# A change to a kernel

A Trainium2 kernel in Tile. Each change is traced through the code before it is run; then its result is given, and at the end why.

## The inputs

From the reference program:

~~~python
kernel_name = 'mk_adaln_d1_jaxref_r8_b2aa2c'
~~~

The reference program's inputs, by name, type and shape:

~~~text
L0_attn_x: float32 [32, 256, 128]
L0_attn_W_qkv: float32 [3072, 128]
L0_attn_b_qkv: float32 [3072]
L0_attn_W_o: float32 [128, 1024]
L0_attn_b_o: float32 [128]
L0_ffn_gate_weight: float32 [32, 128]
L0_ffn_gate_bias: float32 [32]
L0_ffn_w_gate: float32 [32, 128, 64]
L0_ffn_w_up: float32 [32, 128, 64]
L0_ffn_w_down: float32 [32, 64, 128]
L0_ffn_shared_w_gate: float32 [128, 64]
L0_ffn_shared_w_up: float32 [128, 64]
L0_ffn_shared_w_down: float32 [64, 128]
L0_ffn_anchor_w_gate: float32 [16, 128, 32]
L0_ffn_anchor_w_up: float32 [16, 128, 32]
L0_ffn_anchor_w_down: float32 [16, 32, 128]
L0_c: float32 [32, 128]
L0_wmod: float32 [128, 768]
~~~

## The kernel

This version passes the check below. Parts that the changes do not touch are left out, as marked.

~~~python
from contextlib import ExitStack
import concourse.bass as bass
import concourse.tile as tile
from concourse import mybir
from concourse._compat import with_exitstack
from concourse.masks import make_identity
F32 = mybir.dt.float32
U32 = mybir.dt.uint32
AF = mybir.ActivationFunctionType
ALU = mybir.AluOpType
AX = mybir.AxisListType
PSUM = bass.MemoryType.PSUM
DRAM = bass.MemoryType.DRAM
P = 128
B, S, D = 32, 256, 128
H, DH = 16, 64
E, EI = 32, 64
NG = 4
# ... lines 19 to 21 left out
SI = 64
CH = 512
NT = CH // P
BPC = CH // S
NCH = B * S // CH
NP = H // 2
NE = E * EI // P
NA = L * LI // P
LN_EPS = 1e-5
RMS_EPS = 1.1920929e-07
BIG = 1e30
# ... lines 33 to 42 stand in the diff
    tc: tile.TileContext,
    x: bass.AP,
    w_qkv: bass.AP,
    b_qk: bass.AP,
# ... lines 47 to 49 left out
    gate_w: bass.AP,
    gate_b: bass.AP,
# ... lines 52 to 63 left out
):
    nc = tc.nc
    x_v = x.rearrange("(c i p) d -> c p i d", p=P, i=NT)
    out_v = out.rearrange("(c i p) d -> c p i d", p=P, i=NT)
    const = ctx.enter_context(tc.tile_pool(name="const", bufs=1))
# ... lines 69 to 74 stand in the diff
        t = early.tile(shape, F32, tag=name, name=name)
        eng.dma_start(out=t, in_=src)
        return t
    ct_sb = load("ct_sb", [P, B], c_t, nc.sync)
    wmod_sb = load("wmod_sb", [P, 6 * D], wmod, nc.sync)
    wqkv_sb = load("wqkv_sb", [P, 3, H * DH], w_qkv.rearrange("c m f -> m c f"), nc.scalar)
    bqk_sb = load("bqk_sb", [P, 2, NP], b_qk.rearrange("c p t -> p c t"), nc.scalar)
    bv_sb = load("bv_sb", [P, H * DH], b_v.partition_broadcast(P), nc.scalar)
    bo_sb = load("bo_sb", [B, D], b_o.partition_broadcast(B), nc.scalar)
    wo_sb = load("wo_sb", [P, NP, D], w_o.rearrange("(t p) m -> p t m", p=P), nc.scalar)
    gw_sb = load("gw_sb", [P, E], gate_w, nc.scalar)
    gb_sb = load("gb_sb", [P, E], gate_b.partition_broadcast(P), nc.scalar)
    wd_sb = wpool.tile([P, NE, D], F32, tag="wd_sb", name="wd_sb")
    ad_sb = wpool.tile([P, NA, D], F32, tag="ad_sb", name="ad_sb")
    sg_sb = wpool.tile([P, SI], F32, tag="sg_sb", name="sg_sb")
    su_sb = wpool.tile([P, SI], F32, tag="su_sb", name="su_sb")
    sd_sb = wpool.tile([P, D], F32, tag="sd_sb", name="sd_sb")
    def late_loads():
        nc.sync.dma_start(out=wd_sb, in_=w_down.rearrange("(k p) m -> p k m", p=P))
        nc.sync.dma_start(out=ad_sb, in_=an_down.rearrange("(k p) m -> p k m", p=P))
        nc.sync.dma_start(out=sg_sb, in_=sh_gate)
        nc.sync.dma_start(out=su_sb, in_=sh_up)
        for h in range(P // SI):
            nc.sync.dma_start(out=sd_sb[h * SI : (h + 1) * SI], in_=sh_down)
    ident = const.tile([P, P], F32, tag="ident", name="ident")
# ... lines 100 to 102 left out
    for blk in (0, 2):
        nc.gpsimd.affine_select(
# ... lines 105 to 108 left out
            base=0,
            pattern=[[1, P]],
            channel_multiplier=-1,
        )
    mask = mask.rearrange("p a b -> p (a b)")
    before = const.tile([P, NG, NG], F32, tag="before", name="before")
# ... lines 115 to 121 left out
    nc.gpsimd.affine_select(
        out=behind, in_=behind, compare_op=ALU.is_ge, fill=1.0, base=0,
        pattern=[[-1, P]], channel_multiplier=1,
# ... lines 125 to 127 left out
    first = const.tile([P, 1], F32, tag="first", name="first")
    nc.gpsimd.memset(first, 0.0)
    nc.gpsimd.memset(first[0:1], 1.0)
    row_of = const.tile([P, NT], F32, tag="row_of", name="row_of")
    nc.gpsimd.iota(
        row_of, pattern=[[1, NT]], base=B * S, channel_multiplier=NT,
        allow_small_or_imprecise_dtypes=True,
    )
    tile_no = const.tile([P, LISTS, 1], F32, tag="tile_no", name="tile_no")
    nc.gpsimd.iota(
# ... lines 138 to 146 stand in the diff
    nc.gpsimd.iota(
        origin, pattern=[[SPAN, NG]], base=0, channel_multiplier=0,
        allow_small_or_imprecise_dtypes=True,
    )
    rows_d = dram.tile([NG * SPAN + CH, ROW], F32, tag="rows_d", name="rows_d")
    blank = early.tile([P, NT, ROW], F32, tag="blank", name="blank")
    nc.gpsimd.memset(blank, 0.0)
    for g in range(NG):
        nc.gpsimd.memset(blank[:, :, D + (g + 1) * GW - 1 : D + (g + 1) * GW], NOWHERE)
    BLANKS = (NG * SPAN + CH) // CH
# ... lines 157 to 163 left out
    gate_dram = dram.tile([B, D], F32, tag="gate_dram", name="gate_dram")
    with tc.tile_pool(name="mod", bufs=1) as mp, tc.tile_pool(
        name="mod_ps", bufs=1, space=PSUM
    ) as mps:
# ... lines 168 to 181 left out
        for n, dst in ((0, mod[:, 4, :]), (1, gbm)):
            g, neg, sgn = (
                mp.tile([B, D], F32, tag=f"{k}{n}", name=f"{k}_{n}") for k in ("g", "neg", "sgn")
# ... lines 185 to 189 left out
            nc.vector.tensor_scalar(sgn, g, 0.0, 2.0, ALU.is_ge, ALU.mult)
            nc.vector.tensor_scalar_add(sgn, sgn, -1.0)
            nc.vector.tensor_mul(dst, sgn, neg)
        nc.vector.tensor_mul(mod[:, 5, :], mod[:, 4, :], bo_sb)
        nc.sync.dma_start(out=mod_dram[:, 4:6], in_=mod[:, 4:6])
        nc.sync.dma_start(out=gate_dram, in_=gbm)
    x1_all, h2_all = [], []
# ... lines 197 to 220 stand in the diff
        ps_wo = actx.enter_context(tc.tile_pool(name="ps_wo", bufs=1, space=PSUM))
        chunk = [{} for _ in range(NCH)]
        step_of = {}
        TPB = NT // BPC
        def by_batch(row):
            return row.unsqueeze(2).to_broadcast([P, BPC, TPB, D])
        def tokens(t):
            return t.rearrange("p (b i) d -> p b i d", b=BPC)
        def rsqrt(src, eps, name):
            e = small.tile([P, NT], F32, tag="rs_in", name=f"{name}_in")
            nc.gpsimd.tensor_scalar_add(e, src, eps)
# ... lines 232 to 256 left out
        def modulated(dst, h, mb):
            for out_, op, j in ((h, ALU.mult, 1), (dst, ALU.add, 0)):
                for b in range(BPC):
                    part = slice(b * TPB, (b + 1) * TPB)
                    nc.gpsimd.tensor_tensor(
                        out_[:, part, :], h[:, part, :],
                        mb[:, b, j, :].unsqueeze(1).to_broadcast([P, TPB, D]), op,
                    )
        def transposed(src, name):
            pt = ps_mm.tile([P, CH], F32, tag="mm", name=name)
            for i in range(NT):
# ... lines 268 to 274 stand in the diff
                .partition_broadcast(P),
            )
            return mb
        def load_x(c):
            xt = xin.tile([P, NT, D], F32, tag="xt", name=f"xt_{c}")
            nc.sync.dma_start(out=xt, in_=x_v[c])
            chunk[c].update(x=xt)
        def load_mod1(c):
            chunk[c]["mb"] = batch_rows(c, 0, "mb")
# ... lines 284 to 291 left out
        def norm1_squares(c, half):
            if half == 0:
                chunk[c]["ss"] = small.tile([P, NT], F32, tag="ss", name=f"ss_{c}")
            for i in range(half * NT // 2, (half + 1) * NT // 2):
                sq = ln.tile([P, D], F32, tag="sq", name=f"sq_{c}_{i}")
# ... lines 297 to 299 left out
        def norm1_scale(c):
            h = chunk[c]["h"]
            ms = small.tile([P, NT], F32, tag="ms", name=f"ms_{c}")
            nc.gpsimd.tensor_scalar_mul(ms, chunk[c].pop("ss"), 1.0 / D)
            r = rsqrt(ms, RMS_EPS, f"rms_{c}")
# ... lines 305 to 311 stand in the diff
            c, j = divmod(h2, 2)
            if i == 0:
                step_of["v", h2] = vp.tile([P, NT, CH], F32, tag="vt", name=f"v_{c}_{j}")
            pv = ps_mm.tile([P, CH], F32, tag="mm", name=f"pv_{c}_{j}_{i}")
# ... lines 316 to 327 left out
            pq = ps_mm.tile([P, CH], F32, tag="mm", name=f"pq_{s}")
# ... lines 329 to 338 left out
            pk = ps_mm.tile([P, CH], F32, tag="mm", name=f"pk_{s}")
# ... lines 340 to 347 left out
        def score_products(s):
            q, k = step_of.pop(("q", s)), step_of.pop(("k", s))
            ps = []
            for b in range(BPC):
                o = b * S
                pb = [
                    ps_sc.tile([P, 3 * P], F32, tag="sc", name=f"psc_{s}_{b}_{h}")
# ... lines 355 to 372 left out
        def lowest(s, b, h):
            ps, mn = step_of["ps", s][b][h], step_of["mn", s]
# ... lines 375 to 397 left out
        def scaled_values(s):
            c, t = divmod(s, NP)
            vt, rc = step_of["v", s // HALF], step_of.pop(("rc", s))
            vs = vsp.tile([P, BPC * 2, 2, DH], F32, tag="vs", name=f"vs_{s}")
# ... lines 402 to 412 left out
        def weighted_sums(s):
            vs, es = step_of.pop(("vs", s)), step_of.pop(("e", s))
            pav = ps_av.tile([P, CH], F32, tag="av", name=f"pav_{s}")
# ... lines 416 to 432 left out
        def project(s):
            c, t = divmod(s, NP)
            if t == 0:
                chunk[c]["po"] = ps_wo.tile([P, NT, D], F32, tag="po", name=f"po_{c}")
# ... lines 437 to 468 left out
        def norm2_modulate(c):
            rows = rowp.tile([P, NT, ROW], F32, tag="rows", name=f"rows_{c}")
            modulated(rows[:, :, 0:D], chunk[c].pop("xh"), chunk[c].pop("mb2"))
            chunk[c]["rows"] = rows
        def norm2_turn(c):
            nc.scalar.copy(h2_all[c], transposed(chunk[c]["rows"][:, :, 0:D], f"pth_{c}"))
        def t_(shape, tag, c, dt=F32):
            return rt.tile([P, *shape], dt, tag=tag, name=f"{tag}_{c}")
        def route_logits(c):
            h2 = h2_all[c]
            pl = ps_mm.tile([P, NT, E], F32, tag="mm", name=f"pl_{c}")
            for i in range(NT):
# ... lines 481 to 494 stand in the diff
            nc.vector.tensor_add(sc, chunk[c]["sig"], gb_sb.unsqueeze(1).to_broadcast([P, NT, E]))
            scg = sc.rearrange("p t (g e) -> p (t g) e", g=NG)
            n = EPG // 2
            hi, lo = t_([NT * NG, n], "hi0", c), t_([NT * NG, n], "lo0", c)
# ... lines 499 to 501 left out
        def route_merge(c, n):
            hi, lo = chunk[c]["hi"], chunk[c]["lo"]
            hi2, lo2 = t_([NT * NG, n], f"hi{n}", c), t_([NT * NG, n], f"lo{n}", c)
            mid = t_([NT * NG, n], f"mid{n}", c)
# ... lines 506 to 552 left out
        def route_ranks(c):
            cnt, gm = counts.pop(c), chunk[c]["gm"]
            pr = ps_mm.tile([P, NT + 1, NG], F32, tag="mm", name=f"pr_{c}")
# ... lines 556 to 560 left out
                pr[:, 0:NT, :].rearrange("p i g -> p (i g)"), behind,
                gm.rearrange("p i g -> p (i g)"), start=False, stop=True,
            )
            at = t_([NT + 1, NG], "at", c)
# ... lines 565 to 572 stand in the diff
            hi = t_([NT, NG], "at_hi", c)
            ab = t_([2, NT], "ab", c)
            at = at[:, 0:NT, :]
            nc.vector.tensor_tensor(at, at, gm, ALU.mult)
            nc.vector.tensor_tensor(hi, at, gp, ALU.subtract)
            nc.vector.tensor_reduce(ab[:, 0, :], hi, AX.X, ALU.min)
            nc.vector.tensor_reduce(ab[:, 1, :], at, AX.X, ALU.max)
            ix = rt.tile([P, 2, NT], U32, tag="ix", name=f"ix_{c}", bufs=2)
            nc.vector.tensor_copy(ix, ab)
            nc.vector.tensor_tensor(
                at, at, ab[:, 0, :].unsqueeze(2).to_broadcast([P, NT, NG]), ALU.is_equal
# ... lines 584 to 626 left out
        def route_write(c):
            w, ws, one = (chunk[c].pop(k) for k in ("w", "ws", "one"))
            meta = chunk[c]["rows"][:, :, D:].rearrange("p i (g w) -> p i g w", w=GW)
# ... lines 630 to 635 left out
            pair = one.rearrange("p t (g l e) -> p t g l e", g=NG, e=2)
# ... lines 637 to 639 left out
        def route_send(c, n):
            rows, ix = chunk[c]["rows"], chunk[c]["ix"]
            i, k = divmod(n, 2)
            sent = nc.gpsimd.indirect_dma_start(
                out=rows_d[:, :],
                out_offset=bass.IndirectOffsetOnAxis(ap=ix[:, k, i : i + 1], axis=0),
                in_=rows[:, i, :],
                in_offset=None,
                bounds_check=NG * SPAN - 1,
                oob_is_err=False,
# ... lines 650 to 680 stand in the diff
            (-15, END, load_mod1),
            (-14, MID, norm1_moments),
            (-13, MID, norm1_aggregate),
            (-12, END, norm1_normalize),
            (-11, END, norm1_modulate),
            (-10, END, lambda c: norm1_squares(c, 0)),
            (-9, END, lambda c: norm1_squares(c, 1)),
            (-8, END, norm1_scale),
            (-5, END, norm1_turn),
            (7, END, load_mods),
# ... lines 691 to 705 left out
            (23, END, route_counts),
            (23, MID, route_top),
            (24, TOP, lambda c: route_marks(c, 6)),
            (24, END, route_ranks),
            (24, MID, lambda c: route_marks(c, 1)),
            (25, TOP, route_weights),
            (26, TOP, route_place),
            (26, END, route_write),
            *(
                (at, END, lambda c, n=n: route_send(c, n))
# ... lines 716 to 721 stand in the diff
                portions.setdefault(c * NP + at, []).append((where, portion, c))
        def deal(s, where):
# ... lines 724 to 729 stand in the diff
            for where in (TOP, MID, END):
                deal(at, where)
        for i in range(NT):
            values(0, i)()
        for s in range(2):
# ... lines 735 to 742 stand in the diff
                write_blank(i)
            ahead = s + 2 < NS
            deal(s, TOP)
            if s < NS:
# ... lines 747 to 751 left out
            if 1 <= s <= NS:
# ... lines 753 to 762 left out
            if s < NS:
# ... lines 764 to 767 left out
            deal(s, MID)
            if s // HALF + 1 < 2 * NCH:
                values(s // HALF + 1, s % HALF)()
# ... lines 771 to 851 stand in the diff
                    out=w[:, 0:KU, :].rearrange("p k f -> p (k f)"),
                    in_=src[:, bass.ds(g * (KU * P), KU * P)],
                )
                nc.sync.dma_start(out=w[:, KU, :], in_=srca[:, bass.ds(g * P, P)])
# ... lines 856 to 866 stand in the diff
            nc.vector.tensor_reduce(m, mm.rearrange("p i g w -> p i w g"), AX.X, ALU.add)
            ix = mp.tile([P, NT], U32, tag="ix", name=f"iy_{j}", bufs=5)
            nc.vector.tensor_copy(ix, m[:, :, GW - 1])
            t.update(m=m, ix=ix)
# ... lines 871 to 880 stand in the diff
            bt = bcp.tile([P, KU + 1, CH], F32, tag="bt", name=f"bt_{j}")
            for q in range(2):
                nc.sync.dma_start(
                    out=bt[q * EI : (q + 1) * EI, 0:KU, :],
                    in_=cd[q * KU : (q + 1) * KU].partition_broadcast(EI),
                )
            for q in range(NG):
                nc.sync.dma_start(
                    out=bt[q * LI : (q + 1) * LI, KU, :],
                    in_=cd[2 * KU + q].partition_broadcast(LI),
                )
            t["bt"] = bt
# ... lines 893 to 907 stand in the diff
            nc.scalar.activation(a, pg, AF.Silu)
            nc.vector.tensor_mul(a, a, pu)
            nc.vector.tensor_mul(a, a, t["bt"][:, k, :])
# ... lines 911 to 919 stand in the diff
                else ad_sb.rearrange("p k d -> p (k d)")[:, bass.ds(t["g"] * D, D)]
            )
            for i in range(NT):
                nc.tensor.matmul(
                    t["py"][:, i, :], a[:, i * P : (i + 1) * P], w,
                    start=k == 0 and i == 0, stop=k == KU and i == NT - 1,
                )
        def send(j):
            t = T[j]
            y = yp.tile([P, NT, D], F32, tag="y", name=f"y_{j}")
            nc.scalar.copy(y, t.pop("py"))
            ix = t.pop("ix")
            for i in range(NT):
                sent = nc.gpsimd.indirect_dma_start(
                    out=y_d[:, :],
                    out_offset=bass.IndirectOffsetOnAxis(ap=ix[:, i : i + 1], axis=0),
                    in_=y[:, i, :],
                    in_offset=None,
                    bounds_check=2 * B * S - 1,
# ... lines 939 to 965 stand in the diff
                if prev is not None:
                    down(*prev)
                    if prev[1] == KU:
# ... lines 969 to 1004 stand in the diff
    import concourse.tile as _tile
    from concourse import mybir as _mybir
    from concourse.bass_utils import run_bass_kernel_spmd as _run
    def get(name):
        return _np.asarray(inputs["L0_" + name])
    b_qkv = get("attn_b_qkv").reshape(H * DH, 3).T
    host = {
        "x": get("attn_x").reshape(B * S, D),
        "w_qkv": get("attn_W_qkv").reshape(H * DH, 3, D).transpose(1, 2, 0),
        "b_qk": b_qkv[0:2].reshape(2, NP, P).transpose(0, 2, 1),
# ... lines 1015 to 1033 left out
    for name, a in host.items():
        a = _np.ascontiguousarray(a)
        arrays[f"in_{name}_dram"] = a
        args.append(
            nc.dram_tensor(
# ... lines 1039 to 1041 left out
    args.append(nc.dram_tensor("out_0_dram", (B * S, D), F32, kind="ExternalOutput").ap())
# ... lines 1043 to 1046 left out
~~~

## The check

Each version is built for the chip and then run in the instruction-level simulator with its race detector on. The run must end, and the outputs must be finite and agree with the reference within bounds. A version can fail by a data race, a semaphore race, a deadlock, NaN or inf, wrong values, a read of memory that it has not written, or a refusal by the build. The simulator fills memory that was never written with NaN and refuses most reads of bytes that still belong to an earlier tile. Tile gives a tile its slot at its first write; tiles of one tag take their slots in the order in which the code first writes them, while other ready work may be reordered; a deadlock over slots is found when the kernel is built.

## Change 1, to the kernel above

~~~diff
--- before.py
+++ after.py
@@ -33,10 +33,14 @@
 FILL = 2e30
 MARK = 3e30
 LISTS = 2 * B * S // CH + NG - 1
+EARLY = 6
+FIRST = 2 * (EARLY + 1) - (NG - 1)
+LEVELS = (6, 8, 10, 12, 14, 15)
 SPAN = B * S + CH
 GW = EPG + L // NG + 1
 ROW = D + NG * GW
 NOWHERE = 4.0 * B * S
+MAXT = B * S // CH
 @with_exitstack
 def adaln_block_kernel(
     ctx: ExitStack,
@@ -69,6 +73,12 @@
     wpool = ctx.enter_context(tc.tile_pool(name="weights", bufs=1))
     keep = ctx.enter_context(tc.tile_pool(name="keep", bufs=1))
     dram = ctx.enter_context(tc.tile_pool(name="scratch", bufs=1, space=DRAM))
+    xin = ctx.enter_context(tc.tile_pool(name="xin", bufs=4))
+    nin = ctx.enter_context(tc.tile_pool(name="nin", bufs=1))
+    ln = ctx.enter_context(tc.tile_pool(name="ln", bufs=1))
+    small = ctx.enter_context(tc.tile_pool(name="small", bufs=2))
+    rt = ctx.enter_context(tc.tile_pool(name="route", bufs=1))
+    rowp = ctx.enter_context(tc.tile_pool(name="rows", bufs=3))
     until_experts = ctx.enter_context(ExitStack())
     early = until_experts.enter_context(tc.tile_pool(name="early", bufs=1))
     def load(name, shape, src, eng):
@@ -138,9 +148,9 @@
         tile_no, pattern=[[1, LISTS], [0, 1]], base=0, channel_multiplier=0,
         allow_small_or_imprecise_dtypes=True,
     )
-    fulls = const.tile([P, 1, B * S // CH], F32, tag="fulls", name="fulls")
+    fulls = const.tile([P, 1, MAXT + 1], F32, tag="fulls", name="fulls")
     nc.gpsimd.iota(
-        fulls, pattern=[[0, 1], [CH, B * S // CH]], base=0, channel_multiplier=0,
+        fulls, pattern=[[0, 1], [CH, MAXT + 1]], base=0, channel_multiplier=0,
         allow_small_or_imprecise_dtypes=True,
     )
     origin = const.tile([P, NG], F32, tag="origin", name="origin")
@@ -197,24 +207,19 @@
     for c in range(NCH):
         x1_all.append(keep.tile([P, NT, D], F32, tag=f"x1_{c}", name=f"x1_{c}"))
         h2_all.append(keep.tile([P, CH], F32, tag=f"h2_{c}", name=f"h2_{c}"))
-    total = const.tile([P, NG], F32, tag="total", name="total")
     NS = NCH * NP
     LAG = 2
     HALF = NP // 2
+    kept = const.tile([P, len(LEVELS), NG], F32, tag="kept", name="kept")
     with ExitStack() as actx:
         actx.enter_context(tc.manual_schedule())
-        xin = actx.enter_context(tc.tile_pool(name="xin", bufs=4))
-        nin = actx.enter_context(tc.tile_pool(name="nin", bufs=2))
-        ln = actx.enter_context(tc.tile_pool(name="ln", bufs=1))
-        small = actx.enter_context(tc.tile_pool(name="small", bufs=2))
-        rt = actx.enter_context(tc.tile_pool(name="route", bufs=1))
-        qk = actx.enter_context(tc.tile_pool(name="qk", bufs=3))
-        vp = actx.enter_context(tc.tile_pool(name="v", bufs=2))
-        sp = actx.enter_context(tc.tile_pool(name="s", bufs=4 * (LAG + 1)))
-        st = actx.enter_context(tc.tile_pool(name="st", bufs=LAG + 2))
-        vsp = actx.enter_context(tc.tile_pool(name="vs", bufs=2))
-        zp = actx.enter_context(tc.tile_pool(name="z", bufs=2))
-        rowp = actx.enter_context(tc.tile_pool(name="rows", bufs=3))
+        nt_pool = until_experts.enter_context(tc.tile_pool(name="n_t", bufs=2))
+        qk = until_experts.enter_context(tc.tile_pool(name="qk", bufs=3))
+        vp = until_experts.enter_context(tc.tile_pool(name="v", bufs=2))
+        st = until_experts.enter_context(tc.tile_pool(name="st", bufs=LAG + 2))
+        vsp = until_experts.enter_context(tc.tile_pool(name="vs", bufs=2))
+        zp = until_experts.enter_context(tc.tile_pool(name="z", bufs=2))
+        sp = until_experts.enter_context(tc.tile_pool(name="s", bufs=4 * (LAG + 1)))
         ps_sc = actx.enter_context(tc.tile_pool(name="ps_sc", bufs=4, space=PSUM))
         ps_mm = actx.enter_context(tc.tile_pool(name="ps_mm", bufs=2, space=PSUM))
         ps_av = actx.enter_context(tc.tile_pool(name="ps_av", bufs=1, space=PSUM))
@@ -268,7 +273,7 @@
                 nc.tensor.transpose(pt[:, i * P : (i + 1) * P], src[:, i, :], ident)
             return pt
         def batch_rows(c, first_row, tag):
-            mb = nin.tile([P, BPC, 2, D], F32, tag=tag, name=f"{tag}_{c}", bufs=1)
+            mb = nin.tile([P, BPC, 2, D], F32, tag=tag, name=f"{tag}_{c}")
             nc.sync.dma_start(
                 out=mb,
                 in_=mod_dram[c * BPC : (c + 1) * BPC, first_row : first_row + 2]
@@ -305,7 +310,7 @@
             for i in range(NT):
                 nc.gpsimd.tensor_scalar_mul(h[:, i, :], h[:, i, :], r[:, i : i + 1])
         def norm1_turn(c):
-            n_t = nin.tile([P, CH], F32, tag="n_t", name=f"n_t_{c}")
+            n_t = nt_pool.tile([P, CH], F32, tag="n_t", name=f"n_t_{c}")
             nc.scalar.copy(n_t, transposed(chunk[c].pop("h"), f"ptn_{c}"))
             chunk[c]["n"] = n_t
         def values(h2, i):
@@ -481,14 +486,12 @@
                 nc.tensor.matmul(
                     pl[:, i, :], h2[:, i * P : (i + 1) * P], gw_sb, start=True, stop=True
                 )
-            ex = t_([NT, E], "ex", c)
-            nc.scalar.activation(ex, pl, AF.Exp, scale=-1.0)
-            chunk[c]["ex"] = ex
+            th = t_([NT, E], "th", c)
+            nc.scalar.activation(th, pl, AF.Tanh, scale=0.5)
+            chunk[c]["th"] = th
         def route_sigmoid(c):
-            ex = chunk[c].pop("ex")
-            nc.vector.tensor_scalar_add(ex, ex, 1.0)
             sig = t_([NT, E], "sig", c)
-            nc.vector.reciprocal(sig, ex)
+            nc.vector.tensor_scalar(sig, chunk[c].pop("th"), 0.5, 0.5, ALU.mult, ALU.add)
             chunk[c]["sig"] = sig
         def route_pairs(c):
             sc = t_([NT, E], "scb", c)
@@ -565,8 +568,10 @@
             nc.scalar.copy(at, pr)
             if c + 1 < NCH:
                 nc.gpsimd.tensor_scalar_mul(new_counts(c + 1)[:, 0, :], at[:, NT, :], first)
-            else:
-                nc.gpsimd.tensor_tensor(total, at[:, NT, :], origin, ALU.subtract)
+            if c in LEVELS:
+                nc.gpsimd.tensor_tensor(
+                    kept[:, LEVELS.index(c), :], at[:, NT, :], origin, ALU.subtract
+                )
             chunk[c]["at"] = at
         def route_place(c):
             gm, gp, at = (chunk[c].pop(k) for k in ("gm", "gp", "at"))
@@ -650,31 +655,11 @@
             )
             tc.declare_no_dep(sent.ins, group="rows", reason="each row is written once")
             tc.add_to_no_dep_group("rows", sent.ins)
-        def shared(n):
-            cs = 2 * n, 2 * n + 1
-            pg, pu = (ps_sc.tile([P, CH], F32, tag="sc", name=f"{k}_{n}") for k in ("sg", "su"))
-            for ps, w in ((pg, sg_sb), (pu, su_sb)):
-                for h, c in enumerate(cs):
-                    nc.tensor.matmul(
-                        ps[h * SI : (h + 1) * SI], w, h2_all[c], start=True, stop=True
-                    )
-            a = sp.tile([P, CH], F32, tag="e", name=f"sa_{n}")
-            nc.scalar.activation(a, pg, AF.Silu)
-            nc.vector.tensor_mul(a, a, pu)
-            py = [ps_sc.tile([P, NT, D], F32, tag="sc", name=f"sy_{c}") for c in cs]
-            for i in range(NT):
-                for h in range(2):
-                    nc.tensor.matmul(
-                        py[h][:, i, :],
-                        a[h * SI : (h + 1) * SI, i * P : (i + 1) * P],
-                        sd_sb[h * SI : (h + 1) * SI],
-                        start=True,
-                        stop=True,
-                    )
-            for h, c in enumerate(cs):
-                (nc.scalar.copy, nc.vector.tensor_copy)[h](
-                    h2_all[c], py[h].rearrange("p i d -> p (i d)")
-                )
+            if c > EARLY:
+                tc.declare_no_dep(
+                    sent.ins, group="first tiles", reason="they hold rows of earlier chunks"
+                )
+                tc.add_to_no_dep_group("late rows", sent.ins)
         TOP, MID, END = range(3)
         table = [
             (-15, END, load_x),
@@ -716,6 +701,131 @@
                 for n, at in enumerate((27, 27, 27, 27, 28, 29, 29, 30))
             ),
         ]
+        def k_(shape, tag, dt=F32):
+            return const.tile([P, *shape], dt, tag=tag, name=tag)
+        def i_(tag, pattern, base=0):
+            t = k_([n for _, n in pattern], tag)
+            nc.gpsimd.iota(
+                t, pattern=pattern, base=base, channel_multiplier=0,
+                allow_small_or_imprecise_dtypes=True,
+            )
+            return t
+        full, taken = k_([1, NG], "full"), k_([1, NG], "taken")
+        opened = k_([len(LEVELS), NG], "opened")
+        def wide(tag, name, n, k):
+            t = rt.tile([P, (LISTS - FIRST) * len(LEVELS) * NG], F32, tag=f"seg_{tag}", name=name)
+            return t[:, 0 : n * k].rearrange("p (n k) -> p n k", k=k)
+        def count_tiles(out_, counts_, at_least):
+            n = counts_.shape[1]
+            cmp = wide("in", f"cmp_{at_least}", n * NG, MAXT)
+            bound = fulls[:, :, 1:] if at_least else fulls[:, :, 0:MAXT]
+            nc.vector.tensor_tensor(
+                cmp, counts_.rearrange("p l g -> p (l g)").unsqueeze(2)
+                .to_broadcast([P, n * NG, MAXT]),
+                bound.to_broadcast([P, n * NG, MAXT]), ALU.is_ge if at_least else ALU.is_gt,
+            )
+            nc.vector.tensor_reduce(out_.rearrange("p l g -> p (l g)"), cmp, AX.X, ALU.add)
+        def sums_before(n_tiles, name):
+            K = n_tiles.shape[1]
+            ends = [rt.tile([P, 1, 32], F32, tag=f"ends{i}", name=f"{name}_{i}") for i in range(2)]
+            nc.vector.tensor_copy(ends[0][:, 0, 0:K], n_tiles)
+            d = 1
+            while d < K:
+                a, b = ends
+                nc.vector.tensor_copy(b[:, :, 0:d], a[:, :, 0:d])
+                nc.vector.tensor_add(b[:, :, d:K], a[:, :, d:K], a[:, :, 0 : K - d])
+                ends = [b, a]
+                d *= 2
+            begin = ends[1]
+            nc.vector.tensor_sub(begin[:, 0, 0:K], ends[0][:, 0, 0:K], n_tiles)
+            return begin[:, :, 0:K], ends[0][:, :, 0:K]
+        class Tiles:
+            def __init__(self, n, segments, name):
+                self.n, self.K, self.name = n, segments, name
+                self.count, self.row = k_([segments], f"{name}_n"), k_([segments], f"{name}_r")
+                self.where = k_([2, n], f"{name}_where")
+                self.table = k_([2, n], f"{name}_table", U32)
+                self.mine = k_([n, NG], f"{name}_mine")
+            def steps(self):
+                n, K, name = self.n, self.K, self.name
+                box = {}
+                def a():
+                    box["begin"], box["end"] = sums_before(self.count, name)
+                def b():
+                    begin, end = box["begin"], box["end"]
+                    no = tile_no[:, 0:n, :].to_broadcast([P, n, K])
+                    box["in"] = wide("in", f"{name}_in", n, K)
+                    box["ge"] = wide("ge", f"{name}_ge", n, K)
+                    nc.vector.tensor_tensor(box["in"], no, begin.to_broadcast([P, n, K]), ALU.is_ge)
+                    nc.vector.tensor_tensor(box["ge"], no, end.to_broadcast([P, n, K]), ALU.is_ge)
+                def c():
+                    nc.vector.tensor_sub(box["in"], box["in"], box["ge"])
+                    nc.vector.scalar_tensor_tensor(
+                        box["begin"][:, 0, :], box["begin"][:, 0, :], -float(CH), self.row,
+                        ALU.mult, ALU.add,
+                    )
+                def d():
+                    nc.vector.tensor_tensor(
+                        box["ge"], box["in"], box["begin"].to_broadcast([P, n, K]), ALU.mult
+                    )
+                    nc.vector.tensor_reduce(self.where[:, 1, :], box["ge"], AX.X, ALU.add)
+                def e():
+                    nc.vector.tensor_tensor(
+                        box["ge"].rearrange("p n (l g) -> p n l g", g=NG),
+                        box["in"].rearrange("p n (l g) -> p n l g", g=NG),
+                        tile_no[:, 0:NG, 0].unsqueeze(1).unsqueeze(2)
+                        .to_broadcast([P, n, K // NG, NG]),
+                        ALU.mult,
+                    )
+                    nc.vector.tensor_reduce(self.where[:, 0, :], box["ge"], AX.X, ALU.add)
+                def f():
+                    no = tile_no[:, 0:n, 0]
+                    w = self.where[:, 1, :]
+                    nc.vector.scalar_tensor_tensor(w, no, float(CH), w, ALU.mult, ALU.add)
+                    past = rt.tile([P, n], F32, tag="seg_past", name=f"{name}_past")
+                    nc.vector.tensor_tensor(
+                        past, no, box["end"][:, 0, K - 1 : K].to_broadcast([P, n]), ALU.is_ge
+                    )
+                    blank_ = rt.tile([P, n], F32, tag="seg_blank", name=f"{name}_blank")
+                    nc.vector.tensor_scalar(
+                        blank_, no, -float(CH), float(NG * SPAN), ALU.mult, ALU.add
+                    )
+                    nc.vector.tensor_mul(blank_, blank_, past)
+                    nc.vector.tensor_add(w, w, blank_)
+                def g():
+                    nc.vector.tensor_copy(self.table, self.where)
+                    nc.vector.tensor_tensor(
+                        self.mine,
+                        self.where[:, 0, :].unsqueeze(2).to_broadcast([P, n, NG]),
+                        tile_no[:, 0:NG, 0].unsqueeze(1).to_broadcast([P, n, NG]),
+                        ALU.is_equal,
+                    )
+                return [a, b, c, d, e, f, g]
+        first_tiles = Tiles(FIRST, NG, "ft")
+        other_tiles = Tiles(LISTS - FIRST, len(LEVELS) * NG, "ot")
+        def open_first():
+            count_tiles(full, kept[:, 0:1, :], True)
+            nc.vector.tensor_copy(first_tiles.count, full[:, 0, :])
+            nc.vector.tensor_copy(first_tiles.row, origin)
+        def count_taken():
+            begin, _ = sums_before(full[:, 0, :], "tk")
+            nc.vector.tensor_scalar(
+                taken, begin, -1.0, float(FIRST), ALU.mult, ALU.add
+            )
+            nc.vector.tensor_scalar_max(taken, taken, 0.0)
+            nc.vector.tensor_tensor(taken, taken, full, ALU.min)
+        def open_others():
+            count_tiles(opened, kept, False)
+            n = other_tiles.count.rearrange("p (l g) -> p l g", g=NG)
+            r = other_tiles.row.rearrange("p (l g) -> p l g", g=NG)
+            nc.vector.tensor_sub(n[:, 0:1], opened[:, 0:1], taken)
+            nc.vector.tensor_sub(n[:, 1:], opened[:, 1:], opened[:, 0:-1])
+            nc.vector.tensor_copy(r[:, 0:1], taken)
+            nc.vector.tensor_copy(r[:, 1:], opened[:, 0:-1])
+            nc.vector.scalar_tensor_tensor(
+                r, r, float(CH), origin.unsqueeze(1).to_broadcast([P, len(LEVELS), NG]),
+                ALU.mult, ALU.add,
+            )
         portions = {}
         for c in range(NCH):
             for at, where, portion in table:
@@ -724,6 +834,8 @@
             for w, portion, c in portions.get(s, []):
                 if w == where:
                     portion(c)
+        for n, portion in enumerate([open_first, count_taken, *first_tiles.steps()]):
+            portions.setdefault((EARLY + 4) * NP + n, []).append((END, lambda c, p=portion: p(), 0))
         nc.gpsimd.memset(new_counts(0), 0.0)
         nc.gpsimd.tensor_scalar_mul(counts[0][:, 0, :], origin, first)
         for at in range(min(portions), 0):
@@ -735,8 +847,7 @@
             query_product(s)()
             key_product(s)()
         blanks = list(range(BLANKS))
-        last = max(portions)
-        for s in range(last + 1):
+        for s in range(NS + LAG + 1):
             if s == NP + 1:
                 late_loads()
             for i in blanks[s * 5 : s * 5 + 5]:
@@ -771,81 +882,38 @@
             if LAG < s <= NS + LAG:
                 project(s - LAG - 1)
             deal(s, END)
-            if s > last - NCH // 2:
-                shared(s - last + NCH // 2 - 1)
-    until_experts.close()
-    with ExitStack() as bctx:
-        bctx.enter_context(tc.manual_schedule())
-        tab = bctx.enter_context(tc.tile_pool(name="table", bufs=1))
-        rwp = bctx.enter_context(tc.tile_pool(name="rw", bufs=4))
-        wp = bctx.enter_context(tc.tile_pool(name="gw", bufs=4))
-        mp = bctx.enter_context(tc.tile_pool(name="meta", bufs=3))
-        bcp = bctx.enter_context(tc.tile_pool(name="bc", bufs=3))
-        hid = bctx.enter_context(tc.tile_pool(name="hid", bufs=3))
-        yp = bctx.enter_context(tc.tile_pool(name="y", bufs=3))
-        fin = bctx.enter_context(tc.tile_pool(name="fin", bufs=4))
-        cwd = bctx.enter_context(tc.tile_pool(name="cwd", bufs=3, space=DRAM))
-        ps_g = bctx.enter_context(tc.tile_pool(name="ps_g", bufs=2, space=PSUM))
-        ps_u = bctx.enter_context(tc.tile_pool(name="ps_u", bufs=2, space=PSUM))
-        ps_y = bctx.enter_context(tc.tile_pool(name="ps_y", bufs=2, space=PSUM))
-        ps_t = bctx.enter_context(tc.tile_pool(name="ps_t", bufs=2, space=PSUM))
+        until_experts.close()
+        rwp = actx.enter_context(tc.tile_pool(name="rw", bufs=4, reuse_waits="tile"))
+        wp = actx.enter_context(tc.tile_pool(name="gw", bufs=3, reuse_waits="tile"))
+        mp = actx.enter_context(tc.tile_pool(name="meta", bufs=3, reuse_waits="tile"))
+        bcp = actx.enter_context(tc.tile_pool(name="bc", bufs=3, reuse_waits="tile"))
+        yp = actx.enter_context(tc.tile_pool(name="y", bufs=3, reuse_waits="tile"))
+        fin = actx.enter_context(tc.tile_pool(name="fin", bufs=3, reuse_waits="tile"))
+        hid = actx.enter_context(tc.tile_pool(name="hid", bufs=3, reuse_waits="tile"))
+        cwd = actx.enter_context(tc.tile_pool(name="cwd", bufs=3, space=DRAM))
         y_d = dram.tile([2 * B * S, D], F32, tag="y_d", name="y_d")
-        gate = tab.tile([P, B, D], F32, tag="gate", name="gate")
-        nc.sync.dma_start(out=gate, in_=gate_dram.partition_broadcast(P))
-        def tt(shape, tag, dt=F32):
-            return tab.tile([P, *shape], dt, tag=tag, name=tag)
-        MAXT = B * S // CH
-        full = tt([NG, MAXT], "full")
-        nc.vector.tensor_tensor(
-            full, total.unsqueeze(2).to_broadcast([P, NG, MAXT]),
-            fulls.to_broadcast([P, NG, MAXT]), ALU.is_gt,
-        )
-        tiles = tt([NG], "tiles")
-        nc.vector.tensor_reduce(tiles, full, AX.X, ALU.add)
-        ends = tt([1, NG], "ends")
-        upto = tt([NG, NG], "upto")
-        nc.vector.tensor_tensor(
-            upto, before, tiles.unsqueeze(1).to_broadcast([P, NG, NG]), ALU.mult
-        )
-        nc.vector.tensor_reduce(ends[:, 0, :], upto, AX.X, ALU.add)
-        nc.vector.tensor_add(ends[:, 0, :], ends[:, 0, :], tiles)
-        skip = tt([1, NG], "skip")
-        nc.vector.tensor_scalar(
-            skip[:, 0, :], tiles, -float(CH), float(SPAN), ALU.mult, ALU.add
-        )
-        past = tt([LISTS, NG], "past")
-        nc.vector.tensor_tensor(
-            past, tile_no.to_broadcast([P, LISTS, NG]), ends.to_broadcast([P, LISTS, NG]), ALU.is_ge
-        )
-        where = tt([2, LISTS], "where")
-        nc.vector.tensor_reduce(where[:, 0, :], past, AX.X, ALU.add)
-        nc.vector.tensor_scalar_min(where[:, 0, :], where[:, 0, :], float(NG - 1))
-        nc.vector.tensor_tensor(past, past, skip.to_broadcast([P, LISTS, NG]), ALU.mult)
-        nc.vector.tensor_reduce(where[:, 1, :], past, AX.X, ALU.add)
-        nc.vector.scalar_tensor_tensor(
-            where[:, 1, :], tile_no[:, :, 0], float(CH), where[:, 1, :], ALU.mult, ALU.add
-        )
-        nc.vector.tensor_scalar_min(where[:, 1, :], where[:, 1, :], float(NG * SPAN))
-        table = tt([2, LISTS], "table", U32)
-        nc.vector.tensor_copy(table, where)
-        mine = tt([LISTS, NG], "mine")
-        nc.vector.tensor_tensor(
-            mine,
-            where[:, 0, :].unsqueeze(2).to_broadcast([P, LISTS, NG]),
-            tile_no[:, 0:NG, 0].unsqueeze(1).to_broadcast([P, LISTS, NG]),
-            ALU.is_equal,
-        )
         KU = EPG * EI // P
         T = [{} for _ in range(LISTS)]
-        def fetch(j):
+        for j in range(LISTS):
+            T[j]["of"] = (first_tiles, j) if j < FIRST else (other_tiles, j - FIRST)
+        def fetch_rows(j):
             t = T[j]
-            g = nc.sync.value_load(table[0:1, 0, j : j + 1], min_val=0, max_val=NG - 1)
-            r = nc.sync.value_load(table[0:1, 1, j : j + 1], min_val=0, max_val=NG * SPAN)
+            of, n = t["of"]
+            t["g_sp"] = nc.sync.value_load(of.table[0:1, 0, n : n + 1], min_val=0, max_val=NG - 1)
+            r = nc.sync.value_load(of.table[0:1, 1, n : n + 1], min_val=0, max_val=NG * SPAN)
             t["rw"] = rwp.tile([P, NT, ROW], F32, tag="rw", name=f"rw_{j}")
-            nc.sync.dma_start(
+            got = nc.sync.dma_start(
                 out=t["rw"],
                 in_=rows_d[bass.ds(r, CH), :].rearrange("(p i) f -> p i f", i=NT),
             )
+            if j < FIRST:
+                tc.declare_no_dep(
+                    got.ins, group="late rows", reason="this tile holds rows of earlier chunks"
+                )
+                tc.add_to_no_dep_group("first tiles", got.ins)
+        def fetch_weights(j):
+            t = T[j]
+            g = t.pop("g_sp")
             for key, src, srca in (("wg", w_gate, an_gate), ("wu", w_up, an_up)):
                 w = wp.tile([P, KU + 1, P], F32, tag=key, name=f"{key}_{j}")
                 nc.sync.dma_start(
@@ -856,11 +924,12 @@
                 t[key] = w
         def weights_mine(j):
             t = T[j]
+            of, n = t["of"]
             mm = mp.tile([P, NT, NG, GW], F32, tag="mm", name=f"mm_{j}", bufs=1)
             nc.vector.tensor_tensor(
                 mm,
                 t["rw"][:, :, D:].rearrange("p i (g w) -> p i g w", w=GW),
-                mine[:, j, :].unsqueeze(1).unsqueeze(3).to_broadcast([P, NT, NG, GW]),
+                of.mine[:, n, :].unsqueeze(1).unsqueeze(3).to_broadcast([P, NT, NG, GW]),
                 ALU.mult,
             )
             m = mp.tile([P, NT, GW], F32, tag="m", name=f"m_{j}")
@@ -871,10 +940,10 @@
         def weights_turn(j):
             t = T[j]
             m = t.pop("m")
-            pc = ps_t.tile([GW - 1, CH], F32, tag="t", name=f"pc_{j}")
+            pc = ps_mm.tile([GW - 1, CH], F32, tag="mm", name=f"pc_{j}")
             for i in range(NT):
                 nc.tensor.transpose(pc[:, i * P : (i + 1) * P], m[:, i, 0 : GW - 1], ident)
-            cwt = mp.tile([GW - 1, CH], F32, tag="cwt", name=f"cwt_{j}")
+            cwt = mp.tile([GW - 1, CH], F32, tag="cwt", name=f"cwt_{j}", bufs=2)
             nc.scalar.copy(cwt, pc)
             cd = cwd.tile([GW - 1, CH], F32, tag="cd", name=f"cd_{j}")
             nc.sync.dma_start(out=cd, in_=cwt)
@@ -893,15 +962,16 @@
         def rows_turn(j):
             t = T[j]
             rw = t.pop("rw")
-            ph = ps_t.tile([P, CH], F32, tag="t", name=f"ph_{j}")
+            ph = ps_mm.tile([P, CH], F32, tag="mm", name=f"ph_{j}")
             for i in range(NT):
                 nc.tensor.transpose(ph[:, i * P : (i + 1) * P], rw[:, i, 0:D], ident)
             t["h"] = mp.tile([P, CH], F32, tag="h", name=f"h_{j}", bufs=2)
             nc.scalar.copy(t["h"], ph)
         def up(j, k):
             t = T[j]
-            pg = ps_g.tile([P, CH], F32, tag="pg", name=f"pg_{j}_{k}")
-            pu = ps_u.tile([P, CH], F32, tag="pu", name=f"pu_{j}_{k}")
+            pg, pu = (
+                ps_sc.tile([P, CH], F32, tag="sc", name=f"{n}_{j}_{k}") for n in ("pg", "pu")
+            )
             nc.tensor.matmul(pg, t["wg"][:, k, :], t["h"], start=True, stop=True)
             nc.tensor.matmul(pu, t["wu"][:, k, :], t["h"], start=True, stop=True)
             a = hid.tile([P, CH], F32, tag="a", name=f"a_{j}_{k}")
@@ -911,9 +981,16 @@
             return a
         def down(j, k, a):
             t = T[j]
+            of, n = t["of"]
             if k == 0:
-                t["g"] = nc.tensor.value_load(table[0:1, 0, j : j + 1], min_val=0, max_val=NG - 1)
-                t["py"] = ps_y.tile([P, NT, D], F32, tag="py", name=f"py_{j}")
+                t["g"] = nc.tensor.value_load(
+                    of.table[0:1, 0, n : n + 1], min_val=0, max_val=NG - 1
+                )
+                t["py"] = (
+                    ps_av.tile([P, NT, D], F32, tag="av", name=f"py_{j}")
+                    if j % 2
+                    else ps_wo.tile([P, NT, D], F32, tag="po", name=f"py_{j}")
+                )
             w = (
                 wd_sb.rearrange("p k d -> p (k d)")[:, bass.ds(t["g"] * (KU * D) + k * D, D)]
                 if k < KU
@@ -939,27 +1016,100 @@
                     oob_is_err=False,
                 )
                 tc.declare_no_dep(sent.ins, group="y", reason="each row is written once")
+                tc.declare_no_dep(sent.ins, group="read y", reason="those tokens are complete")
                 tc.add_to_no_dep_group("y", sent.ins)
-        def gate_of(c):
-            return (
-                gate[:, c * BPC : (c + 1) * BPC, :]
-                .unsqueeze(2)
-                .to_broadcast([P, BPC, NT // BPC, D])
-            )
-        def add_shared(c):
-            sh = h2_all[c].rearrange("p (b i d) -> p b i d", b=BPC, d=D)
-            x1 = x1_all[c].rearrange("p (b i) d -> p b i d", b=BPC)
+        def shared_up(n):
+            cs = 2 * n, 2 * n + 1
+            pg, pu = (ps_sc.tile([P, CH], F32, tag="sc", name=f"{k}_{n}") for k in ("sg", "su"))
+            for ps, w in ((pg, sg_sb), (pu, su_sb)):
+                for h, c in enumerate(cs):
+                    nc.tensor.matmul(
+                        ps[h * SI : (h + 1) * SI], w, h2_all[c], start=True, stop=True
+                    )
+            a = hid.tile([P, CH], F32, tag="a", name=f"sa_{n}")
+            nc.scalar.activation(a, pg, AF.Silu)
+            nc.vector.tensor_mul(a, a, pu)
+            return n, a
+        def shared_down(n, a, banks):
+            cs = 2 * n, 2 * n + 1
+            py = [
+                p.tile([P, NT, D], F32, tag=tag, name=f"sy_{c}")
+                for c, (p, tag) in zip(cs, banks)
+            ]
+            for i in range(NT):
+                for h in range(2):
+                    nc.tensor.matmul(
+                        py[h][:, i, :],
+                        a[h * SI : (h + 1) * SI, i * P : (i + 1) * P],
+                        sd_sb[h * SI : (h + 1) * SI],
+                        start=True,
+                        stop=True,
+                    )
+            for h, c in enumerate(cs):
+                (nc.scalar.copy, nc.vector.tensor_copy)[h](
+                    h2_all[c], py[h].rearrange("p i d -> p (i d)")
+                )
+        S_ = [{} for _ in range(NCH)]
+        def pass_load(c):
+            t = S_[c]
+            t["s"] = [
+                xin.tile([P, NT, D], F32, tag="xt", name=f"s{k}_{c}") for k in range(2)
+            ]
+            for k, s in enumerate(t["s"]):
+                o = k * B * S + c * CH
+                got = nc.sync.dma_start(
+                    out=s, in_=y_d[o : o + CH].rearrange("(p i) d -> p i d", i=NT)
+                )
+                tc.add_to_no_dep_group("read y", got.ins)
+            t["gate"] = fin.tile([P, BPC, D], F32, tag="gate", name=f"gate_{c}")
+            nc.sync.dma_start(
+                out=t["gate"],
+                in_=gate_dram[c * BPC : (c + 1) * BPC].partition_broadcast(P),
+            )
+        def pass_sum(c):
+            s0, s1 = S_[c]["s"]
+            nc.vector.tensor_add(s0, s0, s1)
+            nc.vector.tensor_add(s0, s0, h2_all[c].rearrange("p (i d) -> p i d", d=D))
             for b in range(BPC):
-                nc.gpsimd.tensor_tensor(sh[:, b], sh[:, b], gate_of(c)[:, b], ALU.mult)
-                nc.gpsimd.tensor_tensor(x1[:, b], x1[:, b], sh[:, b], ALU.add)
-        fetch(0)
-        fetch(1)
-        fetch(2)
+                nc.gpsimd.tensor_tensor(
+                    tokens(s0)[:, b], tokens(s0)[:, b], by_batch(S_[c]["gate"])[:, b], ALU.mult
+                )
+        def pass_out(c):
+            s0 = S_[c]["s"][0]
+            nc.vector.tensor_add(s0, s0, x1_all[c])
+            nc.sync.dma_start(out=out_v[c], in_=s0)
+        for j in range(3):
+            fetch_rows(j)
         for j in range(2):
-            weights_mine(j)
-            weights_turn(j)
-        rows_turn(0)
+            fetch_weights(j)
+        step = NS + LAG + 1
+        PAIRS = NCH // 2 - 1
+        two_banks = tuple(zip((ps_av, ps_wo), ("av", "po")))
         prev = None
+        for n in range(PAIRS):
+            now = shared_up(n)
+            if prev is not None:
+                shared_down(*prev, two_banks)
+            prev = now
+            for where in (TOP, MID, END):
+                deal(step, where)
+            step += 1
+            if n == 1:
+                weights_mine(0)
+            if n == 2:
+                weights_turn(0)
+                weights_mine(1)
+            if n == 3:
+                weights_turn(1)
+            if n == 4:
+                rows_turn(0)
+        shared_down(*prev, two_banks)
+        late = [open_others, *other_tiles.steps()]
+        last = max(portions)
+        complete = [2 * (min(l for l in LEVELS if l >= c) + 1) + NG - 1 for c in range(NCH)]
+        started = 0
+        summing = []
+        prev = pair = None
         for j in range(LISTS):
             for k in range(KU + 1):
                 a = up(j, k)
@@ -969,36 +1119,46 @@
                         send(j - 1)
                 prev = (j, k, a)
                 if k == 0 and j + 3 < LISTS:
-                    fetch(j + 3)
+                    fetch_rows(j + 3)
+                if k == 0 and j + 2 < LISTS:
+                    fetch_weights(j + 2)
                 if k == 1 and j + 2 < LISTS:
                     weights_mine(j + 2)
                 if k == 2 and j + 2 < LISTS:
                     weights_turn(j + 2)
                 if k == 3 and j + 1 < LISTS:
                     rows_turn(j + 1)
-            if 1 <= j <= NCH:
-                add_shared(j - 1)
+                if step <= last:
+                    half = (j * (KU + 1) + k) % 2
+                    for where in ((TOP,), (MID, END))[half]:
+                        deal(step, where)
+                    step += half
+                elif late:
+                    late.pop(0)()
+                elif pair is None:
+                    assert FIRST - 3 > j
+                    pair = shared_up(PAIRS)
+                elif len(pair) > 1:
+                    shared_down(*pair, ((ps_mm, "mm"), (ps_mm, "mm")))
+                    pair = (PAIRS,)
+                if k == 1 and summing:
+                    pass_sum(summing[0])
+                if k == 3 and summing:
+                    pass_out(summing.pop())
+                if k == 4 and started < NCH and complete[started] <= j:
+                    pass_load(started)
+                    summing.append(started)
+                    started += 1
         down(*prev)
         send(LISTS - 1)
-        def close(c, s0):
-            nc.vector.tensor_add(s0, s0, x1_all[c])
-            nc.scalar.dma_start(out=out_v[c], in_=s0)
-        open_sum = None
-        for c in range(NCH):
-            s0, s1 = (fin.tile([P, NT, D], F32, tag=f"s{k}", name=f"s{k}_{c}") for k in range(2))
-            for k, s in enumerate((s0, s1)):
-                o = k * B * S + c * CH
-                nc.sync.dma_start(
-                    out=s, in_=y_d[o : o + CH].rearrange("(p i) d -> p i d", i=NT)
-                )
-            nc.vector.tensor_add(s0, s0, s1)
-            s4 = s0.rearrange("p (b i) d -> p b i d", b=BPC)
-            for b in range(BPC):
-                nc.gpsimd.tensor_tensor(s4[:, b], s4[:, b], gate_of(c)[:, b], ALU.mult)
-            if open_sum is not None:
-                close(*open_sum)
-            open_sum = c, s0
-        close(*open_sum)
+        for c in summing:
+            pass_sum(c)
+            pass_out(c)
+        for c in range(started, NCH):
+            pass_load(c)
+        for c in range(started, NCH):
+            pass_sum(c)
+            pass_out(c)
 def kernel(**inputs):
     import numpy as _np
     import concourse.bacc as _bacc
~~~

### Trace

1. The hunks in order.
- Constants EARLY=6, FIRST=11, LEVELS and MAXT=16 are added. LISTS stays 35.
- xin, nin, ln, small, rt and rowp move outside, opened before `early`. n_t, qk, v, st, vs, z and s are opened in `until_experts`.
- `fulls` grows to 17 columns. `total` becomes `kept[P,6,4]`.
- Exp plus reciprocal becomes Tanh plus an affine step.
- Late sends get no-dependency groups.
- Tile tables are built in two parts, 11 and 24 entries.
- The attention loop stops at s=130. `until_experts.close()` follows, and then rw, gw, meta, bc, y, fin and hid open while portions are still pending.
- Expert PSUM reuses sc (4), mm (2), av (1) and po (1).
- Shared experts run as seven pairs, then one late pair. Output passes interleave with tiles, and the tail changes.

2. Is FIRST sound? After chunks 0..6 there are 7*512*2 = 7168 entries over four groups, taking two groups per token as LISTS implies. At most 4*511 = 2044 lie in partial tiles, so full tiles number at least ceil(5124/512) = 11. `taken` is min(max(11-begin,0), full), so it sums to 11. The other 24 tiles hold the rest, since ceilings sum to at most 35. The counts agree.

3. Table arithmetic. For a tile inside a segment, the row is `in*(row - begin*CH) + no*CH`, which is right. For a past tile, `in` is 0 and the row becomes `no*CH + NG*SPAN - no*CH` = 34816, the blank block. Group 0 is selected there, with NOWHERE metadata. `wide` holds 24*6*4 = 576 elements; `count_tiles` needs at most 24*16 = 384. Prefix sums for K=24 fit the 32 columns, with d=1,2,4,8,16. `begin` overwrites only the older of the two buffers, so `end` survives.

4. Are the tables ready in time? `open_first` is at step 80. `kept` level 6 is written by `route_ranks(6)` at 48+24 = 72, and chunk 6's last send is at 48+30 = 78. The steps of `first_tiles` end at 88, before `fetch_rows(0)`. In the expert loop `step` starts at 138 and rises every second iteration, so step 150 is dealt by iteration 25. The eight `late` items take iterations 26..33 and the late pair takes 34 and 35. At 34, j=6 and `assert FIRST - 3 > j` holds. `fetch_rows(11)` comes at j=8, iteration 40. The second table is ready.

5. Do the removed dependencies hide an overlap? First tiles read full tiles occupied by chunks 0..6, while later sends go to later positions of each group. `sent` for c<=6 is not in "late rows", so those writes are still waited for. For y, the pass load declares no exemption of its own against "y", so its read-after-write on traced sends remains. `complete[0]` = 2*7+3 = 17, and at j=17, k=4 `send(16)` is already traced. These reads stay ordered.

6. PSUM. sc, mm, av and po make 4+2+1+1 = 8 banks. `shared_down` with `two_banks` takes the slot last used by po_15; whether its reader comes at step 131 depends on left-out table lines. The late pair takes both mm slots and both are evacuated at once by `nc.scalar.copy` and `nc.vector.tensor_copy`. Zero regions do not interact there, since every shared matmul has start=True and no group spans several matmuls.

7. What does the moved close end? The old sequence ran every portion up to `last` and then called `until_experts.close()`. The new one runs `for s in range(NS + LAG + 1)`, ending at 130, closes, and deals steps 131..150 afterwards. `until_experts` holds `early`, and `load` still reads `t = early.tile(shape, F32, tag=name, name=name)`. So ct, wmod, wqkv, bqk, bv, bo, wo, gw_sb and gb_sb all end at that close.

8. Which of these does a pending portion read? `route_logits` has `nc.tensor.matmul(pl[:, i, :], h2[...], gw_sb, ...)`, and `route_pairs` has `nc.vector.tensor_add(sc, chunk[c]["sig"], gb_sb...)`. Their table entries are left out, but chunk 15's last projection is `project(127)` at s=130. Norm2, its modulation and its transpose must follow before the logits of `h2_all[15]` exist. `route_top` and `route_counts` are at offset 23, or step 143. The routing of chunk 15, and very likely of chunk 14 (23+112 = 135 for counts), therefore falls after the close.

9. Could the bytes simply stay untouched? New pools open over the released range. An estimate with `early` laid out in load order, per partition: ct 128, wmod 3072, wqkv 12288, bqk 64, bv 4096, bo 512, wo 4096, so gw_sb starts near 24256 and gb_sb just after. With ROW=180, rw takes 4*2880 = 11520, wg 3*2560 = 7680, and wu starts near 19200. The second wu slot covers 21760..24320 and the third 24320..26880. Together they cover both router operands. wu_1 is written by `fetch_weights(1)`, issued before the first pair step. The exact layout is the allocator's, but about 80 KiB of new tiles is opened over this region.

10. Does any wait protect the values? DMA writes come from the sync queue, and the routing reads on TensorE and VectorE come later in the program. A wait for earlier readers of gw_sb does nothing for a reader issued afterwards. If releases did count the later readers, wu_1 would wait on chunk 15's routing, while bt_0 sits behind wu_1 on sync and blocks the multiply of `up(0, 0)`. A cycle would then threaten. No line reloads the operands or copies them into `const`. Either way these reads are unsound.

11. Other neighbours. Tanh replaces Exp; the Trainium skill's "ScalarE: Activation LUTs" gives tanh a 4 ULP budget against 400 for exp, so accuracy does not worsen. `add_shared` and its gate tile are replaced by `pass_sum`, which reads `h2_all` after the shared copies; the pairs up to 6 are done before tile 0 and pair 7 by iteration 35. No fault there.

12. Weighing: the tables, no-dependency groups and PSUM reuse hold up on the printed lines. The defect met first is that `gw_sb` and `gb_sb` are read after `early` has been closed and expert tiles placed in its space. The likeliest report is a read of bytes that now belong to another tile. A slot deadlock at build is the next possibility, then a race or wrong routing values.

Verdict before the run: it reads memory that it has not written, or goes out of bounds (chance of passing: 14 in 100).

### Result

The version deadlocked.

~~~text
DeadlockException: Deadlock detected!
  line 1203, in kernel: with _tile.TileContext(nc) as tc:
~~~

## Trying a fix

Steps 7 to 10 found it, step 10 the cycle: the `DeadlockException` raised at line 1203, on leaving `TileContext`, fits weight slots waiting for `gw_sb` and `gb_sb` readers queued behind them. Both operands must outlive `until_experts.close()`; `const` supplies that without delaying the close.

~~~diff
--- before.py
+++ after.py
@@ -93,6 +93,8 @@
     bo_sb = load("bo_sb", [B, D], b_o.partition_broadcast(B), nc.scalar)
     wo_sb = load("wo_sb", [P, NP, D], w_o.rearrange("(t p) m -> p t m", p=P), nc.scalar)
-    gw_sb = load("gw_sb", [P, E], gate_w, nc.scalar)
-    gb_sb = load("gb_sb", [P, E], gate_b.partition_broadcast(P), nc.scalar)
+    gw_sb = const.tile([P, E], F32, tag="gw_sb", name="gw_sb")
+    nc.scalar.dma_start(out=gw_sb, in_=gate_w)
+    gb_sb = const.tile([P, E], F32, tag="gb_sb", name="gb_sb")
+    nc.scalar.dma_start(out=gb_sb, in_=gate_b.partition_broadcast(P))
     wd_sb = wpool.tile([P, NE, D], F32, tag="wd_sb", name="wd_sb")
     ad_sb = wpool.tile([P, NA, D], F32, tag="ad_sb", name="ad_sb")
~~~

With both router operands in `const`, expert tiles no longer wait for the readers of chunks 14 and 15, and the printed pending portions use pools that stay open. The move adds 256 bytes per partition to the expert phase. The main risk is a left-out norm2 or routing line that takes a tile from a closed pool, or a second slot cycle hidden by the first. The tail leaves only chunk 15 to load, so four `xt` slots suffice. Chance of passing: 77 in 100.

The patched version passed the check.

The passing run confirms that giving `gw_sb` and `gb_sb` a lifetime beyond the close removes the deadlock, which cures the fault for the check. It does not confirm which slots formed the cycle, and the patched version was not run on a chip. The forecast's readers of chunk 14 are a guess at left-out table lines. The early close stays; 256 bytes per partition are given up while experts run. `wpool` would also serve.

## Why change 1 failed

The deciding rule comes from Tile's description: a tile's release depends on all its accessors, readers later in the program included. `tc.manual_schedule()` is taken here to keep the written order, which would leave those readers behind instructions that need the new tiles. The exact cycle rests on an estimated layout and on the offsets of `route_logits` and `route_pairs`, whose table lines are left out. Before the change every portion up to `last` was dealt before `until_experts.close()`, so no expert tile could wait for a routing read still to come.

On a chip. The build stops while the instructions are being ordered, so no program exists and nothing reaches a chip.

The trace in hindsight. Steps 7 to 9 reached the lifetime error, and their sums hold within the estimated layout. Step 10 went wrong where it left "If releases did count the later readers" open, though Tile's release step is described as depending on all accessors. Its sentence "A wait for earlier readers of gw_sb does nothing for a reader issued afterwards" is true of such a wait, but the release waits for the later readers too. Its close, "Either way these reads are unsound", is therefore false: where releases count the later readers, the new write comes after them, and the fault is the cycle and not a stale value. The chain that it had already written was then the one to follow.

Step 12 put "a read of bytes that now belong to another tile" first and the slot deadlock second. Such a read needs a program to simulate, whereas a slot cycle stops the build before one exists. The check's own text says that a deadlock over slots is found when the kernel is built, so the order should have been reversed.

To carry over. When a pool's close moves ahead of deferred portions, list every tile of that pool that they still read. A new tile over those bytes waits for the late readers. Under a fixed order, check whether those readers stand behind instructions that need the new tile: if they do, the build deadlocks.
